# A change to a kernel

A Trainium2 kernel in raw Bass. Each change is traced through the code before it is run; then its result is given, and at the end why.

## The inputs

From the reference program:

~~~python
kernel_name = 'mk_seq_preln_d1_jaxref_r4_785af5'
~~~

The reference program's inputs, by name, type and shape:

~~~text
L0_attn_x: float32 [32, 512, 256]
L0_attn_Wq: float32 [256, 256]
L0_attn_Wk: float32 [256, 256]
L0_attn_Wv: float32 [256, 256]
L0_attn_Wu: float32 [256, 256]
L0_attn_bu: float32 [256]
L0_ffn_W_r: float32 [256, 256]
L0_ffn_W_k: float32 [256, 256]
L0_ffn_W_v: float32 [256, 256]
L0_ffn_mu_r: float32 [256]
L0_ffn_mu_k: float32 [256]
~~~

## The kernel

This version passes the check below. Parts that the changes do not touch are left out, as marked.

~~~python
from contextlib import ExitStack
import concourse.bass as bass
from concourse import mybir
ALU = mybir.AluOpType
ACT = mybir.ActivationFunctionType
AX = mybir.AxisListType
F32 = mybir.dt.float32
F32R = mybir.dt.float32r
BF16 = mybir.dt.bfloat16
P = 128
B, T, C = 32, 512, 256
H, D = 16, 16
HALF = D // 2
CB = C // P
TC = T // P
GH = 4
NG = H // GH
# ... lines 18 to 26 stand in the diff
FIRST, LAST = -3, B + 1
LOOP_FROM, LOOP_PAIRS = 2, 13
CONSTS = 7
LOOP_TO = LOOP_FROM + 2 * LOOP_PAIRS
class Seq:
    def __init__(self, add, i=None):
        self.add, self.i = add, i
    def plus(self, d):
        return Seq(self.add + d, self.i)
    def active(self):
        return self.i is not None or 0 <= self.add < B
    def index(self, eng):
        return self.add if self.i is None else eng.snap(self.i * 2 + self.add)
    def has(self, per, n):
        return self.i is not None or per * self.add + n > 0
    def count(self, per, n):
        if self.i is None:
            return min(max(per * self.add + n, 0), per * B)
# ... lines 45 to 51 stand in the diff
        def sem(name):
            return ctx.enter_context(nc.semaphore(name))
        ident = sb("ident", [P, P])
        WEIGHTS = ("q", "k", "v", "u", "r", "fk", "fv")
        w_hi = {n: sb("w_hi_" + n, [P, CB, C], F32R) for n in WEIGHTS}
        w_lo = {n: sb("w_lo_" + n, [P, CB, C], F32R) for n in WEIGHTS}
        cos_sb = sb("cos_sb", [P, T])
        sin_sb = sb("sin_sb", [P, T])
# ... lines 60 to 67 stand in the diff
        xnT_hi = sb("xnT_hi", [P, CB, T], F32R)
        xnT_lo = sb("xnT_lo", [P, CB, T], F32R)
        stats1 = sb("stats1", [P, TC, 6])
        mv1 = sb("mv1", [P, TC, 2])
        rs1 = sb("rs1", [P, TC])
        nm1 = sb("nm1", [P, TC])
        ve1 = sb("ve1", [P, TC])
# ... lines 75 to 84 stand in the diff
        y = [sb(f"y{n}", [P, TC, C]) for n in range(2)]
        yn = sb("yn", [P, TC, C])
        ynT = sb("ynT", [P, CB, T + 1])
        sums = ynT[:, 0, 1:T + 1]
        stats2 = sb("stats2", [P, TC, 6])
        mv2 = sb("mv2", [P, TC, 2])
        rs2 = sb("rs2", [P, TC])
        nm2 = sb("nm2", [P, TC])
        ve2 = sb("ve2", [P, TC])
        mean2 = sb("mean2", [P, TC])
        mixT = yn[:, :, :].rearrange("p (o c) d -> p o (c d)", o=CB)
        xrT = sb("xrT", [P, CB, T])
        r_hi = sb("r_hi", [P, CB, T], F32R)
        r_lo = sb("r_lo", [P, CB, T], F32R)
        f_hi = sb("f_hi", [P, CB, T], F32R)
        f_lo = sb("f_lo", [P, CB, T], F32R)
        gate = sb("gate", [P, TC, C])
        st_ps = ctx.enter_context(nc.psum_tensor("st_ps", [P, 2, T], F32))
        s_ps = ctx.enter_context(nc.psum_tensor("s_ps", [P, 2, T], F32))
        pv_ps = ctx.enter_context(nc.psum_tensor("pv_ps", [P, 2, T], F32))
        d_ps = ctx.enter_context(nc.psum_tensor("d_ps", [P, 2, T], F32))
        w_qk_in, w_in, c_in, ident_ok, const_ok = sem("w_qk_in"), sem("w_in"), sem("c_in"), sem("ident_ok"), sem("const_ok")
        wT_ready, w_hi_done, wT_done = sem("wT_ready"), sem("w_hi_done"), sem("wT_done")
        x_in, xres_in, parts_out, stack_in = sem("x_in"), sem("xres_in"), sem("parts_out"), sem("stack_in")
        mrow_in, attn_in, out_stored = sem("mrow_in"), sem("attn_in"), sem("out_stored")
        st_ready, s_ready, pv_done = sem("st_ready"), sem("s_ready"), sem("pv_done")
        xT_ready, qk_ready, v_ready = sem("xT_ready"), sem("qk_ready"), sem("v_ready")
# ... lines 112 to 118 stand in the diff
        f_hi_done, f_lo_done = sem("f_hi_done"), sem("f_lo_done")
        a_hi_done, a_lo_done = sem("a_hi_done"), sem("a_lo_done")
        relu_done, tanh_done = sem("relu_done"), sem("tanh_done")
        max_done, msplit = sem("max_done"), sem("msplit")
        ln1_stat, ln2_stat = sem("ln1_stat"), sem("ln2_stat")
        ln1_scale, ln2_scale = sem("ln1_scale"), sem("ln2_scale")
# ... lines 125 to 142 stand in the diff
        BANK = {job: k % 2 for job, k in NUMBER.items()}
        DENSE = ["O1", "V0", "V1", "XT", "WU0", "WU1", "Q0", "Q1", "YT", "K0", "K1", "FK0", "FK1", "R0", "R1", "O0"]
        MAX_T = {1: (0, 1), 5: (0, 2), 9: (0, 3), 13: (1, 0)}
        def bank_reader(b, n):
            while True:
                n -= 2
                if n < 0:
                    n += len(JOBS)
                    b = b.plus(-1)
                if b.i is None and b.add < FIRST:
                    return None
                _, d, _, done, per, k = JOBS[n]
                if b.plus(d).active():
                    return done, b.plus(d).count(per, k)
        def weight_bank(w):
            return (d_ps, st_ps, s_ps, pv_ps)[w // 2][:, w % 2, :]
        def steps(eng, body, first=FIRST):
            for b in range(first, LOOP_FROM):
                body(Seq(b), b % 2)
            with eng.Fori(0, LOOP_PAIRS) as i:
                for par in range(2):
                    body(Seq(LOOP_FROM + par, i), par)
            for b in range(LOOP_TO, LAST + 1):
# ... lines 166 to 174 stand in the diff
            sp.dma_start(xn[:, :, :], x[0].rearrange("(c p) d -> p c d", p=P)).then_inc(x_in, 16)
            for w, src in enumerate((wq, wk, wv, wu, w_r, w_k, w_v)):
                sp.dma_start(probs[:, w // GH, w % GH, :].rearrange("p (o c) -> p o c", o=CB),
                             src.rearrange("(o p) c -> p o c", p=P)).then_inc(w_qk_in if w < 2 else w_in, 16)
            sp.dma_start(cos_sb[:, :], cos_t).then_inc(c_in, 16)
            sp.dma_start(sin_sb[:, :], sin_t).then_inc(c_in, 16)
            sp.dma_start(bu_sb[:, :], bu.rearrange("(a c) -> a c", a=1).to_broadcast([P, C])).then_inc(c_in, 16)
            for n, mu in enumerate((mu_r, mu_k)):
                for o in range(CB):
                    sp.dma_start(mu_sb[:, n, o:o + 1],
                                 mu[o * P:(o + 1) * P].rearrange("(p a) -> p a", a=1)).then_inc(c_in, 16)
            def carry_wait(b):
                if b.i is not None:
                    sp.sem_inc(sp_passed, 1)
            def step(b, par):
                def store_out():
                    s = b.plus(-2)
                    if s.active():
                        n = s.index(sp)
                        sp.wait_ge(out_done, s.count(2, 2))
                        carry_wait(b)
                        sp.dma_start(out[n].rearrange("(c p) d -> p c d", p=P),
                                     gate[:, :, :]).then_inc(out_stored, 16)
                def load_stacks(go):
# ... lines 199 to 201 left out
                    if go == 0:
                        sp.wait_ge(parts_out, s.count(32, 32))
                        carry_wait(b)
# ... lines 205 to 218 stand in the diff
                    sp.wait_ge(attn_done, s.count(4, g + 1))
                    carry_wait(b)
                    if g == 0:
# ... lines 222 to 239 stand in the diff
                        if b.plus(-2).has(2, 2):
                            sp.wait_ge(out_done, b.plus(-2).count(2, 2))
                        carry_wait(b)
                        sp.dma_start(y[par][:, :, :], x[n].rearrange("(c p) d -> p c d", p=P)).then_inc(xres_in, 16)
                def load_x():
                    s = b.plus(3)
                    if s.active():
                        n = s.index(sp)
                        sp.wait_ge(xT_ready, b.plus(2).count(2, 2))
                        carry_wait(b)
                        sp.dma_start(xn[:, :, :], x[n].rearrange("(c p) d -> p c d", p=P)).then_inc(x_in, 16)
                def store_parts(s, half, t):
# ... lines 252 to 261 stand in the diff
                store_parts(b.plus(1), 1 - par, 1)
                load_stacks(0)
# ... lines 264 to 272 left out
                store_parts(b.plus(2), par, 0)
            steps(sp, step, FIRST + 1)
            sp.wait_ge(out_stored, 16 * B)
        @block.gpsimd
        def _(pool):
# ... lines 278 to 282 left out
            nc.gpsimd.memset(mhalf[:, :], -0.5).then_inc(const_ok, 1)
            pool.wait_ge(const_ok, 1)
            def step(b, par):
                def finish():
                    s = b.plus(-2)
                    if s.active():
                        for n in range(2):
                            pool.wait_ge(gated, s.count(2, n + 1))
                            t = gate[:, 2 * n:2 * n + 2, :]
                            nc.gpsimd.tensor_tensor(t, t, y[par][:, 2 * n:2 * n + 2, :], ALU.add).then_inc(out_done, 1)
                def add_bu():
                    s = b.plus(-1)
                    if s.active():
                        pool.wait_ge(xres_in, s.count(16, 16))
                        nc.gpsimd.tensor_tensor(y[1 - par][:, :, :], y[1 - par][:, :, :],
                                                bu_sb[:, :].rearrange("p (a c) -> p a c", a=1)
                                                .to_broadcast([P, TC, C]), ALU.add).then_inc(bu_added, 1)
                def rope_mults(t, r):
                    s = b.plus(2)
                    if s.active() and not first(s):
                        k = 6 * t + 2 * r
                        pool.wait_ge(qk_done, s.count(4, 2 * t + r + 1))
                        if r == 0:
                            if s.plus(-1).has(2, t + 1):
                                pool.wait_ge(sub2, s.plus(-1).count(2, t + 1))
                            nc.gpsimd.tensor_tensor(rot[:, t, 1, :], rope_t[:, 0, :], sin_sb[:, :],
                                                    ALU.mult).then_inc(rope_step, 1)
                            nc.gpsimd.tensor_tensor(rot[:, t, 0, :], rope_t[:, 0, :], cos_sb[:, :],
                                                    ALU.mult).then_inc(rope_step, 1)
                        else:
# ... lines 313 to 318 left out
                def rope_sums(t):
                    s = b.plus(2)
                    if s.active() and not first(s):
                        pool.wait_ge(rope_step, s.count(12, 6 * t + 3))
                        nc.gpsimd.tensor_tensor(rot[:, t, 1, :], rot[:, t, 1, :], rope_t[:, 0, :],
                                                ALU.add).then_inc(rope_step, 1)
# ... lines 325 to 340 stand in the diff
                    if s.active():
                        pool.wait_ge(ynT_done, s.count(2, o + 1))
                        if s.plus(-1).has(2, o + 1):
                            pool.wait_ge(r_lo_done, s.plus(-1).count(2, o + 1))
                        nc.gpsimd.tensor_tensor(xrT[:, o, :], ynT[:, o, 1:T + 1], ynT[:, o, 0:T],
                                                ALU.subtract).then_inc(diff_done, 1)
                def low_r(o):
                    s = b.plus(-1)
                    if s.active():
                        pool.wait_ge(r_hi_done, s.count(2, o + 1))
                        nc.gpsimd.tensor_tensor(r_lo[:, o, :], xrT[:, o, :], r_hi[:, o, :],
                                                ALU.subtract).then_inc(r_lo_done, 1)
                def low_a(o):
                    s = b.plus(-1)
                    if s.active():
                        pool.wait_ge(a_hi_done, s.count(2, o + 1))
                        nc.gpsimd.tensor_tensor(f_lo[:, o, :], attnT[:, o, :], f_hi[:, o, :],
                                                ALU.subtract).then_inc(a_lo_done, 1)
                def low_f(k, o):
                    s = b.plus(-1)
                    if s.active():
                        pool.wait_ge(f_hi_done, s.count(4, 2 * k + o + 1))
                        nc.gpsimd.tensor_tensor(f_lo[:, o, :], mixT[:, o, :], f_hi[:, o, :],
                                                ALU.subtract).then_inc(f_lo_done, 1)
# ... lines 365 to 374 left out
                        pool.wait_ge(relu_done, s.count(2, o + 1))
                        nc.gpsimd.tensor_tensor(mixT[:, o, :], mixT[:, o, :], mixT[:, o, :], ALU.mult).then_inc(ksq_done, 1)
# ... lines 377 to 383 stand in the diff
                rope_mults(0, 0)
                rope_mults(0, 1)
# ... lines 386 to 391 left out
                low_r(0)
                rope_mults(1, 1)
# ... lines 394 to 416 stand in the diff
        def _(act):
            def step(b, par):
                def v_evac(n):
                    s = b.plus(1)
                    if s.active():
                        act.wait_ge(v_ready, s.count(2, n + 1))
                        if b.plus(-1).has(UNITS, UNITS):
                            act.wait_ge(pv_done, b.plus(-1).count(UNITS, UNITS))
                        nc.scalar.activation(
                            v_ext[1 - par][:, 2 * n:2 * n + 2, 0:H * VW].rearrange("p c (h d) -> p c h d", h=H)[:, :, :, 0:D],
                            d_ps[:, BANK["V", n], :].rearrange("p (c h d) -> p c h d", c=2, h=H), ACT.Copy).then_inc(v_done, 1)
                def xT_evac(n):
                    s = b.plus(2)
                    if s.active():
                        act.wait_ge(xT_ready, s.count(2, n + 1))
                        if s.plus(-1).has(2, 2):
                            act.wait_ge(v_ready, s.plus(-1).count(2, 2))
                        nc.scalar.activation(xnT_hi[:, n, :], d_ps[:, BANK["XT", n], :], ACT.Copy).then_inc(xnT_done, 1)
                def yT_evac(n):
                    s = b.plus(-1)
                    if s.active():
# ... lines 438 to 440 left out
                        if b.has(NG, 1):
                            act.wait_ge(attn_done, b.count(NG, 1))
                        nc.scalar.activation(ynT[:, n, 1:T + 1], d_ps[:, BANK["YT", n], :], ACT.Copy).then_inc(ynT_done, 1)
                def norm1(c):
# ... lines 445 to 449 left out
                def norm2(n):
                    s = b.plus(-1)
                    if s.active():
                        act.wait_ge(ln2_scale, s.count(4, 2 * n + 2))
                        if s.plus(-1).has(4, 4):
                            act.wait_ge(f_lo_done, s.plus(-1).count(4, 4))
                        for c in (2 * n, 2 * n + 1):
                            nc.scalar.activation(yn[:, c, :], y[1 - par][:, c, :], ACT.Identity, scale=rs2[:, c:c + 1],
                                                 bias=nm2[:, c:c + 1]).then_inc(yn_done, 1)
                def qk_evac(t, r):
                    s = b.plus(2)
                    if s.active():
                        act.wait_ge(qk_ready, s.count(4, 2 * t + r + 1))
                        if s.has(12, 6 * t):
                            act.wait_ge(rope_step, s.count(12, 6 * t))
                        nc.scalar.activation(rope_t[:, r, :], d_ps[:, BANK["QK"[t], r], :],
                                             ACT.Copy).then_inc(qk_done, 1)
                def high(t):
                    s = b.plus(2)
                    if s.active():
                        act.wait_ge(rope_step, s.count(12, 6 * t + 6))
# ... lines 471 to 480 stand in the diff
                        act.wait_ge(k_ready, s.count(2, n + 1))
                        act.wait_ge(f_lo_done, s.count(4, n + 1))
                        nc.scalar.activation(mixT[:, n, :], d_ps[:, BANK["FK", n], :], ACT.Relu).then_inc(relu_done, 1)
                def high_r(o):
                    s = b.plus(-1)
                    if s.active():
                        act.wait_ge(shift_done, s.count(4, 3 + o))
                        if s.plus(-1).has(2, 2):
                            act.wait_ge(r_ready, s.plus(-1).count(2, 2))
                        nc.scalar.activation(r_hi[:, o, :], xrT[:, o, :], ACT.Copy).then_inc(r_hi_done, 1)
                def high_a(o):
                    s = b.plus(-1)
                    if s.active():
                        act.wait_ge(attn_in, s.count(64 * NG, 64 * 2 * (o + 1)))
                        if s.plus(-1).has(2, 2):
                            act.wait_ge(o_ready, s.plus(-1).count(2, 2))
                        nc.scalar.activation(f_hi[:, o, :], attnT[:, o, :], ACT.Copy).then_inc(a_hi_done, 1)
                def high_f(k, o):
# ... lines 499 to 507 left out
                    nc.scalar.activation(f_hi[:, o, :], mixT[:, o, :], ACT.Copy).then_inc(f_hi_done, 1)
                def tanh(n):
                    s = b.plus(-1)
                    if s.active():
                        act.wait_ge(r_ready, s.count(2, n + 1))
                        if s.has(16, 0):
# ... lines 514 to 520 stand in the diff
                          (6, 0): [(norm2, 0)], (6, 3): [(qk_evac, 0, 0)],
                          (7, 2): [(norm2, 1)], (7, 3): [(qk_evac, 0, 1)], (8, 2): [(yT_evac, 0)],
                          (8, 3): [(yT_evac, 1)], (9, 3): [(qk_evac, 1, 0)], (10, 0): [(high_f, 0, 0)],
                          (10, 1): [(high_f, 0, 1)], (11, 1): [(high, 0)], (10, 3): [(qk_evac, 1, 1)],
# ... lines 525 to 535 stand in the diff
                            n = GH * u + j
                            act.wait_ge(st_ready, b.count(SCORES, n + 1))
                            if j == 0:
                                if b.has(UNITS, u - SLOTS + 1):
                                    act.wait_ge(pv_done, b.count(UNITS, u - SLOTS + 1))
                            nc.scalar.activation(probs[:, u % SLOTS, j, :], st_ps[:, n % 2, :], ACT.Exp,
                                                 scale=float(D) ** -0.5).then_inc(exp_done, 1)
                        for f, *args in extras.get((u, j), []):
# ... lines 544 to 546 left out
        def _(dve):
            def turned_weight(w, name):
                dve.wait_ge(wT_ready, w + 1)
                src = weight_bank(w).rearrange("p (o i c) -> p o i c", o=CB, i=CB)
                scale = 0.5 if name == "fv" else 1.0
                def places(tile):
                    for o in range(CB):
                        for i in range(CB):
                            if name in ("q", "k"):
                                yield (src[:, o, i, :].rearrange("p (h i r) -> p r i h", i=HALF, r=2),
                                       tile[:, i, :].rearrange("p (r i h) -> p r i h", r=2, h=H)[:, :, :, o * 8:o * 8 + 8])
                            else:
                                yield src[:, o, i, :], tile[:, i, o * P:(o + 1) * P]
                for block, dst in places(w_hi[name]):
                    nc.vector.tensor_scalar(dst, block, scale, None, ALU.mult).then_inc(w_hi_done, 1)
                dve.wait_ge(w_hi_done, 4 * w + 4)
                for (block, dst), (_, high) in zip(places(w_lo[name]), places(w_hi[name])):
                    for r in range(2) if name in ("q", "k") else (slice(None),):
                        ins = nc.vector.scalar_tensor_tensor(out=dst[:, r], in0=block[:, r], scalar=scale,
                                                             in1=high[:, r], op0=ALU.mult, op1=ALU.subtract)
# ... lines 567 to 595 stand in the diff
                    blocks = sums.rearrange("p (k r) -> p k r", r=32)
                    if stage == 0:
                        dve.wait_ge(pv_done, s.count(UNITS, TC * (g + 1)))
                        if s.has(NG, g):
                            dve.wait_ge(attn_done, s.count(NG, g))
                        if g == 1 and s.plus(-1).has(4, 4):
                            dve.wait_ge(shift_done, s.plus(-1).count(4, 4))
                        nc.vector.transpose(sums, pv_ps[:, g % 2, :]).then_inc(norm_step, 1)
                    elif stage == 1:
                        dve.wait_ge(norm_step, s.count(3 * NG, 3 * g + 1))
                        nc.vector.reciprocal(inv[:, :], blocks[:, :, D]).then_inc(norm_step, 1)
                        dve.wait_ge(norm_step, s.count(3 * NG, 3 * g + 2))
                        nc.vector.tensor_tensor(blocks[:, :, 0:D], blocks[:, :, 0:D],
                                                inv[:, :].rearrange("p (k r) -> p k r", r=1)
                                                .to_broadcast([P, T // 32, D]), ALU.mult).then_inc(norm_step, 1)
                    else:
                        dve.wait_ge(norm_step, s.count(3 * NG, 3 * g + 3))
                        if s.has(64 * NG, 64 * g):
                            dve.wait_ge(attn_in, s.count(64 * NG, 64 * g))
                        nc.vector.transpose(attn[:, :], sums).then_inc(attn_done, 1)
                def residual(n):
# ... lines 617 to 623 left out
                    nc.vector.tensor_tensor(t, d_ps[:, BANK["WU", n], :], t, ALU.add).then_inc(res_done, 1)
# ... lines 625 to 648 left out
                def stats2_of(n, stage):
                    s = b.plus(-1)
                    if s.active():
                        if stage == 0:
                            dve.wait_ge(res_done, s.count(2, n + 1))
                        layer_stats(s, n, stage, ln2_stat, y[1 - par], stats2, mv2, ve2, mean2, yn_done)
                def split_xnT(n):
                    s = b.plus(2)
                    if s.active():
                        dve.wait_ge(xnT_done, s.count(2, n + 1))
                        nc.vector.tensor_tensor(xnT_lo[:, n, :], d_ps[:, BANK["XT", n], :], xnT_hi[:, n, :],
                                                ALU.subtract).then_inc(xnT_split, 1)
                def shift(n, o):
# ... lines 662 to 667 left out
                    dst = (xrT, mixT)[n]
                    nc.vector.scalar_tensor_tensor(out=dst[:, o, :], in0=xrT[:, o, :], in1=ynT[:, o, 0:T],
                                                   scalar=mu_sb[:, n, o:o + 1], op0=ALU.mult,
                                                   op1=ALU.add).then_inc(shift_done, 1)
                def gate_v(s, n):
                    if s.active():
                        dve.wait_ge(o_ready, s.count(2, n + 1))
                        dve.wait_ge(tanh_done, s.count(2, n + 1))
                        t = gate[:, 2 * n:2 * n + 2, :].rearrange("p c d -> p (c d)")
                        nc.vector.scalar_tensor_tensor(out=t, in0=t, scalar=1.0, in1=d_ps[:, BANK["O", n], :],
                                                       op0=ALU.add, op1=ALU.mult).then_inc(gated, 1)
                def first_rope(t):
                    if not first(b.plus(2)):
                        return
                    k = 6 * t
                    dve.wait_ge(qk_done, 2 * t + 1)
                    nc.vector.tensor_tensor(rot[:, t, 1, :], rope_t[:, 0, :], sin_sb[:, :], ALU.mult).then_inc(rope_step, 1)
                    nc.vector.tensor_tensor(rot[:, t, 0, :], rope_t[:, 0, :], cos_sb[:, :], ALU.mult).then_inc(rope_step, 1)
                    dve.wait_ge(rope_step, k + 2)
                    dve.wait_ge(qk_done, 2 * t + 2)
                    nc.vector.tensor_tensor(rope_t[:, 0, :], rope_t[:, 1, :], cos_sb[:, :], ALU.mult).then_inc(rope_step, 1)
                    dve.wait_ge(rope_step, k + 3)
                    nc.vector.tensor_tensor(rope_t[:, 1, :], rope_t[:, 1, :], sin_sb[:, :], ALU.mult).then_inc(rope_step, 1)
                    nc.vector.tensor_tensor(rot[:, t, 1, :], rot[:, t, 1, :], rope_t[:, 0, :], ALU.add).then_inc(rope_step, 1)
# ... lines 692 to 708 stand in the diff
                          (1, 3): [(normalise, prev, 3, 2)],
                          (2, 1): [(split_max, b, 1, 0)], (2, 2): [(split_max, b, 1, 1)],
# ... lines 711 to 722 left out
                          (13, 3): [(stats1_of, 1, 0)], (14, 0): [(stats1_of, 1, 1)],
                          (14, 1): [(split_max, nxt, 0, 0)], (14, 2): [(split_max, nxt, 0, 1)],
# ... lines 725 to 733 stand in the diff
                        for f, *args in extras.get((u, qc), []):
                            f(*args)
# ... lines 736 to 744 left out
        def _(pe):
            pe.wait_ge(ident_ok, 2)
            pe.wait_ge(w_qk_in, 16 * 2)
            for w in range(7):
                if w == 2:
                    pe.wait_ge(w_in, 16 * 5)
                src = probs[:, w // GH, w % GH, :].rearrange("p (o c) -> p o c", o=CB)
                for o in range(CB):
                    for i in range(CB):
                        ins = nc.tensor.transpose(weight_bank(w)[:, (o * CB + i) * P:(o * CB + i + 1) * P],
                                                  src[:, o, i * P:(i + 1) * P], ident[:, :])
                ins.then_inc(wT_ready, 1)
            pe.wait_ge(wT_done, 2)
            def step(b, par):
                def score_T(u, j):
# ... lines 760 to 785 stand in the diff
                    g, c = divmod(u, TC)
                    pe.wait_ge(exp_done, s.count(SCORES, GH * (u + 1)))
                    if u == 0:
                        pe.wait_ge(v_done, s.count(2, 2))
# ... lines 790 to 796 stand in the diff
                def open_bank(name, n):
                    free = bank_reader(b, NUMBER[name, n])
# ... lines 799 to 801 left out
                def row_max_T(s, g):
                    if not s.active():
                        return
                    pe.wait_ge(max_done, s.count(SCORES, GH * TC * (g + 1)))
                    w = GH * TC
                    bank = open_bank("M", g)
                    nc.tensor.transpose(bank[0:w, 0:P], mx[:, g * w:(g + 1) * w], ident[:, :]).then_inc(mt_ready, 1)
                def turn(s, name, n, src, src_done, done):
# ... lines 810 to 813 left out
                    for c in range(TC):
                        ins = nc.tensor.transpose(bank[:, c * P:(c + 1) * P], src[:, c, n * P:(n + 1) * P], ident[:, :])
                    ins.then_inc(done, 1)
                def products(bank, w, x, first, last):
# ... lines 818 to 845 left out
                def dense(u, half):
# ... lines 847 to 857 left out
                    elif name[:-1] == "V":
                        token_rows(b.plus(1), "V", int(name[-1]), half, weight("v"), (xnT_hi, xnT_lo),
                                   xnT_split, 2, 2, v_ready)
                    elif name[:-1] == "WU":
                        token_rows(prev, "WU", int(name[-1]), half, weight("u"), (f_hi, f_lo), a_lo_done, 2, 2, wu_ready)
                    elif name[:-1] == "R":
                        token_rows(prev, "R", int(name[-1]), half, weight("r"), (r_hi, r_lo), r_lo_done, 2, 2, r_ready)
                    elif name[:-1] == "O":
                        token_rows(b.plus(-2) if name == "O1" else prev, "O", int(name[-1]), half, weight("fv"), (f_hi, f_lo), f_lo_done, 4, 4, o_ready)
                for u in range(UNITS):
                    for j in range(GH):
                        score_T(u, j)
                        score(u, j)
                        if j in (1, 2):
                            dense(u, j - 1)
                    if u == 0:
                        values(b.plus(-1), 1 - par, UNITS - 1)
                    else:
                        values(b, par, u - 1)
                    if u in MAX_T:
                        d, g = MAX_T[u]
                        row_max_T(b.plus(d), g)
# ... lines 880 to 886 stand in the diff
def kernel(**inputs):
    import numpy as np
    import concourse.bacc as bacc
    from concourse.bass_utils import run_bass_kernel_spmd
    half = C // 2
    theta = (np.float32(1.0) / np.float32(10000.0) ** (np.arange(half, dtype=np.float32) / np.float32(half))).astype(np.float32)
    angle = np.arange(T, dtype=np.float32)[None, :] * theta[:, None]
    order = np.arange(half).reshape(H, HALF).T.reshape(-1)
# ... lines 895 to 897 left out
    for name, a in [(n, inputs[n]) for n in _INS] + list(tables.items()):
        a = np.ascontiguousarray(a)
        arrays[f"in_{name}_dram"] = a
        args.append(nc.dram_tensor(f"in_{name}_dram", a.shape, mybir.dt.from_np(a.dtype), kind="ExternalInput").ap())
    args.append(nc.dram_tensor("out_0_dram", (B, T, C), F32, kind="ExternalOutput").ap())
# ... lines 903 to 905 left out
~~~

## The check

Each version is built for the chip and then run in the instruction-level simulator with its race detector on. The run must end, and the outputs must be finite and agree with the reference within bounds. A version can fail by a data race, a semaphore race, a deadlock, NaN or inf, wrong values, a read of memory that it has not written, or a refusal by the build. The simulator fills memory that was never written with NaN and refuses most reads of bytes that still belong to an earlier tile.

## Change 1, to the kernel above

~~~diff
--- before.py
+++ after.py
@@ -18,9 +18,10 @@
 UNITS = NG * TC
 SCORES = UNITS * GH
 LEAD = 7
-COPIES = 6
+COPIES = 3
 SROWS = COPIES * D
-MROWS = 3
+MROWS = 2
+PAIRS = H // 2
 VW = D + 1
 SLOTS = 2
 EPS = 1e-5
@@ -45,7 +46,7 @@
         assert per * self.add + n > 0
         return self.i * (2 * per) + (per * self.add + n)
 def layer_kernel(nc, x, wq, wk, wv, wu, bu, w_r, w_k, w_v, mu_r, mu_k, cos_t, sin_t, out):
-    scratch = nc.dram_tensor("parts_scratch", [2, 2, 3 * D, H * T], BF16)
+    scratch = nc.dram_tensor("parts_scratch", [2, 2, 2 * D, H * T], F32)
     with ExitStack() as ctx:
         def sb(name, shape, dt=F32):
             return ctx.enter_context(nc.sbuf_tensor(name, shape, dt))
@@ -60,8 +61,8 @@
         bu_sb = sb("bu_sb", [P, C])
         mhalf = sb("mhalf", [P, 2])
         mu_sb = sb("mu_sb", [P, 2, CB])
-        q_st = [sb(f"q_st{n}", [P, H, T], BF16) for n in range(2)]
-        k_st = [sb(f"k_st{n}", [P, H, T], BF16) for n in range(2)]
+        q_st = [sb(f"q_st{n}", [P, PAIRS, T], F32R) for n in range(2)]
+        k_st = [sb(f"k_st{n}", [P, PAIRS, T], F32R) for n in range(2)]
         v_ext = [sb(f"v_ext{n}", [P, TC, H * VW + 32 - VW]) for n in range(2)]
         probs = sb("probs", [P, SLOTS, GH, T])
         xn = sb("xn", [P, TC, C])
@@ -75,10 +76,9 @@
         mean1 = sb("mean1", [P, TC])
         rope_t = sb("rope_t", [P, 2, T])
         rot = sb("rot", [P, 2, 2, T])
-        parts = sb("parts", [P, 2, 3, 2, T], BF16)
+        parts = sb("parts", [P, 2, 2, 2, T], F32R)
         mx = sb("mx", [P, H * TC])
-        mres = sb("mres", [GH * TC, P])
-        mparts = sb("mparts", [GH * TC, MROWS, P], BF16)
+        mparts = sb("mparts", [GH * TC, MROWS, P], F32R)
         inv = sb("inv", [P, T // 32])
         attn = sb("attn", [P, T])
         attnT = sb("attnT", [P, CB, T])
@@ -112,7 +112,7 @@
         mt_ready, wu_ready, yT_ready = sem("mt_ready"), sem("wu_ready"), sem("yT_ready")
         k_ready, r_ready, o_ready = sem("k_ready"), sem("r_ready"), sem("o_ready")
         exp_done, xn_done, xnT_done = sem("exp_done"), sem("xn_done"), sem("xnT_done")
-        v_done, hi_done, lo_done = sem("v_done"), sem("hi_done"), sem("lo_done")
+        v_done, hi_done = sem("v_done"), sem("hi_done")
         yn_done, ynT_done = sem("yn_done"), sem("ynT_done")
         xnT_split = sem("xnT_split")
         r_hi_done, r_lo_done = sem("r_hi_done"), sem("r_lo_done")
@@ -125,18 +125,18 @@
         norm_step, attn_done = sem("norm_step"), sem("attn_done")
         res_done, gated = sem("res_done"), sem("gated")
         qk_done, rope_step = sem("qk_done"), sem("rope_step")
-        sub1, sub2 = sem("sub1"), sem("sub2")
+        sub2 = sem("sub2")
         bu_added, diff_done, shift_done = sem("bu_added"), sem("diff_done"), sem("shift_done")
         ksq_done, out_done = sem("ksq_done"), sem("out_done")
         dve_passed, sp_passed = sem("dve_passed"), sem("sp_passed")
-        JOBS = [("O", -2, 1, gated, 2, 2), ("V", 1, 0, v_done, 2, 1), ("M", 0, 1, msplit, 16, 6),
+        JOBS = [("O", -2, 1, gated, 2, 2), ("V", 1, 0, v_done, 2, 1), ("M", 0, 1, msplit, 8, 4),
                 ("V", 1, 1, v_done, 2, 2), ("XT", 2, 0, xnT_split, 2, 1), ("XT", 2, 1, xnT_split, 2, 2),
-                ("WU", -1, 0, res_done, 2, 1), ("WU", -1, 1, res_done, 2, 2), ("M", 0, 2, msplit, 16, 10),
+                ("WU", -1, 0, res_done, 2, 1), ("WU", -1, 1, res_done, 2, 2), ("M", 0, 2, msplit, 8, 6),
                 ("Q", 2, 0, qk_done, 4, 1), ("Q", 2, 1, qk_done, 4, 2),
                 ("YT", -1, 0, ynT_done, 2, 1), ("YT", -1, 1, ynT_done, 2, 2),
-                ("K", 2, 0, qk_done, 4, 3), ("M", 0, 3, msplit, 16, 14), ("K", 2, 1, qk_done, 4, 4),
+                ("K", 2, 0, qk_done, 4, 3), ("M", 0, 3, msplit, 8, 8), ("K", 2, 1, qk_done, 4, 4),
                 ("FK", -1, 0, relu_done, 2, 1), ("FK", -1, 1, relu_done, 2, 2),
-                ("R", -1, 0, tanh_done, 2, 1), ("M", 1, 0, msplit, 16, 2), ("R", -1, 1, tanh_done, 2, 2),
+                ("R", -1, 0, tanh_done, 2, 1), ("M", 1, 0, msplit, 8, 2), ("R", -1, 1, tanh_done, 2, 2),
                 ("O", -1, 0, gated, 2, 1)]
         assert len(JOBS) % 2 == 0
         NUMBER = {(name, n): k for k, (name, _, n, *_) in enumerate(JOBS)}
@@ -166,9 +166,14 @@
                 body(Seq(b), b % 2)
         def first(s):
             return s.i is None and s.add == 0
-        def row_max_at(b, u):
-            h = u + LEAD
-            return (b, h) if h < H else (b.plus(1), h - H)
+        def head_at(p):
+            return p // 2 + PAIRS * (p % 2)
+        def row_max_at(b, u, j):
+            n = GH * (u + LEAD) + j
+            return (b, n) if n < SCORES else (b.plus(1), n - SCORES)
+        def max_place(n):
+            pair, half, qc = n // 8, 1 - n % 2, n % 8 // 2
+            return half, pair, qc
         block = ctx.enter_context(nc.Block())
         @block.sync
         def _(sp):
@@ -205,14 +210,18 @@
                         if b.plus(-1).has(SCORES, SCORES):
                             sp.wait_ge(st_ready, b.plus(-1).count(SCORES, SCORES))
                     n = 1 - par
-                    q_src, k_src = scratch[n, 0], scratch[n, 1]
-                    for part, copies, row in ((0, 3, 0),) if go == 0 else ((1, 2, 3 * D), (2, 1, 5 * D)):
-                        rows = q_src[part * D:(part + 1) * D, :]
-                        rep = bass.AP(rows.tensor, rows.offset, [[0, copies]] + [list(a) for a in rows.ap])
-                        sp.dma_start(q_st[n][row:row + copies * D, :, :].rearrange("p h t -> p (h t)"),
-                                     rep).then_inc(stack_in, 16)
-                        sp.dma_start(k_st[n][row:row + copies * D, :, :].rearrange("p h t -> p (h t)"),
-                                     k_src[0:copies * D, :]).then_inc(stack_in, 16)
+                    for half in range(2):
+                        row, cols = 64 * half, slice(half * PAIRS * T, (half + 1) * PAIRS * T)
+                        high_q = scratch[n, 0][0:D, cols]
+                        twice = bass.AP(high_q.tensor, high_q.offset, [[0, 2]] + [list(a) for a in high_q.ap])
+                        if go == 0:
+                            pieces = ((q_st[n], row, 2 * D, twice), (k_st[n], row, 2 * D, scratch[n, 1][0:2 * D, cols]))
+                        else:
+                            pieces = ((q_st[n], row + 2 * D, D, scratch[n, 0][D:2 * D, cols]),
+                                      (k_st[n], row + 2 * D, D, scratch[n, 1][0:D, cols]))
+                        for dst, at, count, src in pieces:
+                            sp.dma_start(dst[at:at + count, :, :].bitcast(F32).rearrange("p h t -> p (h t)"),
+                                         src).then_inc(stack_in, 16)
                 def move_attn(s, g):
                     if not s.active():
                         return
@@ -222,18 +231,20 @@
                         if s.plus(-1).has(2, 2):
                             sp.wait_ge(wu_ready, s.plus(-1).count(2, 2))
                     for j in range(GH):
-                        row = (g * GH + j) * D
+                        row = head_at(g * GH + j) * D
                         sp.dma_start(attnT[row % P:row % P + D, row // P, :],
                                      attn[32 * j:32 * j + D, :]).then_inc(attn_in, 16)
                 def move_max(s, g):
                     if not s.active():
                         return
-                    sp.wait_ge(msplit, s.count(16, 4 * g + 4))
+                    sp.wait_ge(msplit, s.count(8, 2 * g + 2))
                     dst = q_st[(s.add) % 2]
-                    for m in range(MROWS):
-                        sp.dma_start(dst[SROWS + m:SROWS + m + 1, g * GH:(g + 1) * GH, :]
-                                     .rearrange("p h (c t) -> p (h c) t", c=TC),
-                                     mparts[:, m, :]).then_inc(mrow_in, 16)
+                    for half in range(2):
+                        for m in range(MROWS):
+                            row = 64 * half + SROWS + m
+                            sp.dma_start(dst[row:row + 1, 2 * g:2 * g + 2, :].bitcast(F32)
+                                         .rearrange("p h (c t) -> p (h c) t", c=TC),
+                                         mparts[half * 2 * TC:(half + 1) * 2 * TC, m, :].bitcast(F32)).then_inc(mrow_in, 16)
                 def load_residual():
                     if b.active():
                         n = b.index(sp)
@@ -252,10 +263,10 @@
                     if s.active():
                         sp.wait_ge(sub2, s.count(2, t + 1))
                         carry_wait(b)
-                        if s.plus(-2).has(96, 96):
-                            sp.wait_ge(stack_in, s.plus(-2).count(96, 96))
-                        sp.dma_start(scratch[half, t].rearrange("(k r i) (h c) -> (i h) (k r) c", k=3, r=2, h=H),
-                                     parts[:, t, :, :, :].rearrange("p k r c -> p (k r) c")).then_inc(parts_out, 16)
+                        if s.plus(-2).has(128, 128):
+                            sp.wait_ge(stack_in, s.plus(-2).count(128, 128))
+                        sp.dma_start(scratch[half, t].rearrange("(k r i) (h c) -> (i h) (k r) c", k=2, r=2, h=H),
+                                     parts[:, t, :, :, :].bitcast(F32).rearrange("p k r c -> p (k r) c")).then_inc(parts_out, 16)
                 move_attn(b.plus(-1), 3)
                 move_max(b, 1)
                 store_out()
@@ -325,16 +336,11 @@
                         pool.wait_ge(rope_step, s.count(12, 6 * t + 4))
                         nc.gpsimd.tensor_tensor(rot[:, t, 0, :], rot[:, t, 0, :], rope_t[:, 1, :],
                                                 ALU.subtract).then_inc(rope_step, 1)
-                def rest1(t):
+                def low_parts(t):
                     s = b.plus(2)
                     if s.active() and not first(s):
                         pool.wait_ge(hi_done, s.count(2, t + 1))
-                        nc.gpsimd.tensor_tensor(rot[:, t, :, :], rot[:, t, :, :], parts[:, t, 0, :, :],
-                                                ALU.subtract).then_inc(sub1, 1)
-                def rest2(s, t):
-                    if s.active() and not first(s):
-                        pool.wait_ge(lo_done, s.count(2, t + 1))
-                        nc.gpsimd.tensor_tensor(parts[:, t, 2, :, :], rot[:, t, :, :], parts[:, t, 1, :, :],
+                        nc.gpsimd.tensor_tensor(parts[:, t, 1, :, :], rot[:, t, :, :], parts[:, t, 0, :, :],
                                                 ALU.subtract).then_inc(sub2, 1)
                 def difference(o):
                     s = b.plus(-1)
@@ -377,7 +383,6 @@
                 finish()
                 add_bu()
                 low_a(0)
-                rest2(b.plus(1), 1)
                 low_a(1)
                 for n in range(2):
                     scales(b.plus(-1), n, ln2_stat, ln2_scale, ve2, mean2, rs2, nm2)
@@ -394,23 +399,23 @@
                 square(0)
                 low_r(1)
                 scales(b.plus(3), 0, ln1_stat, ln1_scale, ve1, mean1, rs1, nm1)
-                rest1(0)
+                low_parts(0)
                 square(1)
                 low_f(1, 0)
                 low_f(1, 1)
                 scales(b.plus(3), 1, ln1_stat, ln1_scale, ve1, mean1, rs1, nm1)
                 rope_sums(1)
-                rest2(b.plus(2), 0)
-                rest1(1)
+                low_parts(1)
             step(Seq(FIRST), FIRST % 2)
             for n in range(2):
-                pool.wait_ge(const_ok, 2 * n + 1)
+                pool.wait_ge(const_ok, 3 * n + 1)
                 nc.gpsimd.memset(v_ext[n][:, :, :], 1.0).then_inc(const_ok, 1)
-                pool.wait_ge(const_ok, 2 * n + 2)
-                nc.gpsimd.memset(k_st[n][SROWS:SROWS + MROWS, :, :], 1.0).then_inc(const_ok, 1)
-            pool.wait_ge(const_ok, 5)
+                for half in range(2):
+                    pool.wait_ge(const_ok, 3 * n + 2 + half)
+                    nc.gpsimd.memset(k_st[n][64 * half + 32:64 * half + 64, :, :].bitcast(F32), 1.0).then_inc(const_ok, 1)
+            pool.wait_ge(const_ok, 7)
             nc.gpsimd.memset(ynT[:, :, 0:1], 0.0).then_inc(const_ok, 1)
-            pool.wait_ge(const_ok, 6)
+            pool.wait_ge(const_ok, 8)
             pool.wait_ge(c_in, 16 * CONSTS)
             steps(pool, step, FIRST + 1)
         @block.scalar
@@ -471,10 +476,6 @@
                         if s.plus(-1).has(32, 32):
                             act.wait_ge(parts_out, s.plus(-1).count(32, 32))
                         nc.scalar.activation(parts[:, t, 0, :, :], rot[:, t, :, :], ACT.Copy).then_inc(hi_done, 1)
-                def middle(s, t):
-                    if s.active():
-                        act.wait_ge(sub1, s.count(2, t + 1))
-                        nc.scalar.activation(parts[:, t, 1, :, :], rot[:, t, :, :], ACT.Copy).then_inc(lo_done, 1)
                 def relu(n):
                     s = b.plus(-1)
                     if s.active():
@@ -514,7 +515,7 @@
                             act.wait_ge(out_stored, s.count(16, 0))
                         nc.scalar.activation(gate[:, 2 * n:2 * n + 2, :].rearrange("p c d -> p (c d)"),
                                              d_ps[:, BANK["R", n], :], ACT.Tanh, scale=0.5).then_inc(tanh_done, 1)
-                extras = {(0, 0): [(norm1, 0)], (0, 2): [(norm1, 1)], (1, 0): [(middle, b.plus(1), 1)],
+                extras = {(0, 0): [(norm1, 0)], (0, 2): [(norm1, 1)],
                           (1, 2): [(high_a, 0)], (1, 3): [(v_evac, 0)],
                           (2, 0): [(norm1, 2)], (2, 1): [(norm1, 3)], (2, 3): [(v_evac, 1)],
                           (3, 1): [(high_a, 1)], (3, 2): [(xT_evac, 0)], (3, 3): [(xT_evac, 1)],
@@ -525,11 +526,7 @@
                           (11, 0): [(high_r, 0)], (11, 3): [(relu, 0)], (12, 0): [(high_r, 1)],
                           (12, 3): [(relu, 1)], (13, 1): [(high_f, 1, 0)], (13, 3): [(tanh, 0)],
                           (14, 0): [(high_f, 1, 1)], (14, 3): [(tanh, 1)],
-                          (15, 0): [(middle, b.plus(2), 0)], (15, 2): [(high, 1)]}
-                if first(b.plus(2)):
-                    extras[15, 3] = [(middle, b.plus(2), 1)]
-                elif first(b.plus(1)):
-                    del extras[1, 0]
+                          (15, 2): [(high, 1)]}
                 for u in range(UNITS):
                     for j in range(GH):
                         if b.active():
@@ -567,29 +564,25 @@
                 ins.then_inc(wT_done, 1)
             def step(b, par):
                 def row_max(u, qc):
-                    s, h = row_max_at(b, u)
-                    if s.active():
-                        n = h * TC + qc
+                    s, n = row_max_at(b, u, qc)
+                    if s.active():
+                        half, pair, chunk = max_place(n)
+                        col = GH * TC * (pair // 2) + 2 * TC * half + TC * (pair % 2) + chunk
                         dve.wait_ge(s_ready, s.count(SCORES, n + 1))
-                        nc.vector.tensor_reduce(mx[:, n:n + 1], s_ps[:, n % 2, :], AX.X, ALU.max).then_inc(max_done, 1)
+                        nc.vector.tensor_reduce(mx[:, col:col + 1], s_ps[:, n % 2, :], AX.X, ALU.max).then_inc(max_done, 1)
                 def split_max(s, g, half):
                     if not s.active():
                         return
                     m = d_ps[0:GH * TC, BANK["M", g], 0:P]
                     if half == 0:
                         dve.wait_ge(mt_ready, s.count(4, g + 1))
-                        if s.has(48 * NG, 48 * g):
-                            dve.wait_ge(mrow_in, s.count(48 * NG, 48 * g))
+                        if s.has(64 * NG, 64 * g):
+                            dve.wait_ge(mrow_in, s.count(64 * NG, 64 * g))
                         nc.vector.tensor_scalar(mparts[:, 0, :], m, -1.0, None, ALU.mult).then_inc(msplit, 1)
-                        dve.wait_ge(msplit, s.count(16, 4 * g + 1))
-                        nc.vector.scalar_tensor_tensor(out=mres[:, :], in0=m, scalar=-1.0, in1=mparts[:, 0, :],
+                    else:
+                        dve.wait_ge(msplit, s.count(8, 2 * g + 1))
+                        nc.vector.scalar_tensor_tensor(out=mparts[:, 1, :], in0=m, scalar=-1.0, in1=mparts[:, 0, :],
                                                        op0=ALU.mult, op1=ALU.subtract).then_inc(msplit, 1)
-                    else:
-                        dve.wait_ge(msplit, s.count(16, 4 * g + 2))
-                        nc.vector.tensor_copy(mparts[:, 1, :], mres[:, :]).then_inc(msplit, 1)
-                        dve.wait_ge(msplit, s.count(16, 4 * g + 3))
-                        nc.vector.tensor_tensor(mparts[:, 2, :], mres[:, :], mparts[:, 1, :],
-                                                ALU.subtract).then_inc(msplit, 1)
                 def normalise(s, g, stage):
                     if not s.active():
                         return
@@ -692,17 +685,12 @@
                     dve.wait_ge(rope_step, k + 4)
                     nc.vector.tensor_tensor(rot[:, t, 0, :], rot[:, t, 0, :], rope_t[:, 1, :],
                                             ALU.subtract).then_inc(rope_step, 1)
-                def first_rest(t, part):
+                def first_low(t):
                     if not first(b.plus(2)):
                         return
-                    if part == 0:
-                        dve.wait_ge(hi_done, t + 1)
-                        nc.vector.tensor_tensor(rot[:, t, :, :], rot[:, t, :, :], parts[:, t, 0, :, :],
-                                                ALU.subtract).then_inc(sub1, 1)
-                    else:
-                        dve.wait_ge(lo_done, t + 1)
-                        nc.vector.tensor_tensor(parts[:, t, 2, :, :], rot[:, t, :, :], parts[:, t, 1, :, :],
-                                                ALU.subtract).then_inc(sub2, 1)
+                    dve.wait_ge(hi_done, t + 1)
+                    nc.vector.tensor_tensor(parts[:, t, 1, :, :], rot[:, t, :, :], parts[:, t, 0, :, :],
+                                            ALU.subtract).then_inc(sub2, 1)
                 prev, nxt = b.plus(-1), b.plus(1)
                 extras = {(0, 0): [(gate_v, b.plus(-2), 0)], (0, 3): [(gate_v, b.plus(-2), 1)],
                           (1, 0): [(normalise, prev, 3, 0)], (1, 1): [(normalise, prev, 3, 1)],
@@ -725,9 +713,9 @@
                           (15, 0): [(normalise, b, 2, 0)], (15, 1): [(normalise, b, 2, 1)],
                           (15, 3): [(normalise, b, 2, 2)]}
                 if first(b.plus(2)):
-                    extras[5, 0] = [(first_rope, 0), (first_rope, 1), (first_rest, 0, 0)]
+                    extras[5, 0] = [(first_rope, 0), (first_rope, 1), (first_low, 0)]
                     extras[7, 3] = extras.pop((8, 3)) + extras.pop((9, 1)) + extras.pop((13, 3)) + extras.pop((14, 0))
-                    extras[8, 0] = [(first_rest, 0, 1), (first_rest, 1, 0), (first_rest, 1, 1)]
+                    extras[8, 0] = [(first_low, 1)]
                 for u in range(UNITS):
                     for qc in range(TC):
                         row_max(u, qc)
@@ -760,26 +748,29 @@
                     if not b.active():
                         return
                     g, c = divmod(u, TC)
-                    n, h = GH * u + j, GH * g + j
+                    n, p = GH * u + j, GH * g + j
+                    row, slot = 64 * (p % 2), p // 2
                     if c == 0 and j == 0:
-                        pe.wait_ge(mrow_in, b.count(48 * NG, 48 * (g + 1)))
+                        pe.wait_ge(mrow_in, b.count(64 * NG, 64 * (g + 1)))
                     if b.has(SCORES, n - 1):
                         pe.wait_ge(exp_done, b.count(SCORES, n - 1))
-                    nc.tensor.matmul(st_ps[:, n % 2, :], k_st[par][0:SROWS + MROWS, h, c * P:(c + 1) * P],
-                                     q_st[par][0:SROWS + MROWS, h, :], start=True, stop=True).then_inc(st_ready, 1)
-                def score(u, qc):
-                    s, h = row_max_at(b, u)
-                    if not s.active():
-                        return
-                    n, half = h * TC + qc, s.add % 2
+                    nc.tensor.matmul(st_ps[:, n % 2, :],
+                                     k_st[par][row:row + SROWS + MROWS, slot, c * P:(c + 1) * P],
+                                     q_st[par][row:row + SROWS + MROWS, slot, :], start=True, stop=True).then_inc(st_ready, 1)
+                def score(u, j):
+                    s, n = row_max_at(b, u, j)
+                    if not s.active():
+                        return
+                    half, slot, qc = max_place(n)
+                    row, at = 64 * half, s.add % 2
                     if n == 0:
-                        pe.wait_ge(stack_in, s.count(96, 96))
+                        pe.wait_ge(stack_in, s.count(128, 128))
                         if first(s):
                             pe.wait_ge(wT_done, 7)
                     if s.has(SCORES, n - 1):
                         pe.wait_ge(max_done, s.count(SCORES, n - 1))
-                    nc.tensor.matmul(s_ps[:, n % 2, :], q_st[half][0:SROWS, h, qc * P:(qc + 1) * P],
-                                     k_st[half][0:SROWS, h, :], start=True, stop=True).then_inc(s_ready, 1)
+                    nc.tensor.matmul(s_ps[:, n % 2, :], q_st[at][row:row + SROWS, slot, qc * P:(qc + 1) * P],
+                                     k_st[at][row:row + SROWS, slot, :], start=True, stop=True).then_inc(s_ready, 1)
                 def values(s, half, u):
                     if not s.active():
                         return
@@ -790,7 +781,7 @@
                     if c == 0 and s.has(3 * NG, 3 * g - 5):
                         pe.wait_ge(norm_step, s.count(3 * NG, 3 * g - 5))
                     for j in range(GH):
-                        h = GH * g + j
+                        h = head_at(GH * g + j)
                         ins = nc.tensor.matmul(pv_ps[32 * j:32 * j + 32, g % 2, :], v_ext[half][:, c, VW * h:VW * h + 32],
                                                probs[:, u % SLOTS, j, :], start=(c == 0), stop=(c == TC - 1))
                     ins.then_inc(pv_done, 1)
@@ -880,7 +871,7 @@
             for b in range(FIRST, -1):
                 step(Seq(b), b % 2)
             pe.wait_ge(wT_done, 4)
-            pe.wait_ge(const_ok, 6)
+            pe.wait_ge(const_ok, 8)
             steps(pe, step, -1)
 _INS = ["L0_attn_x", "L0_attn_Wq", "L0_attn_Wk", "L0_attn_Wv", "L0_attn_Wu", "L0_attn_bu",
         "L0_ffn_W_r", "L0_ffn_W_k", "L0_ffn_W_v", "L0_ffn_mu_r", "L0_ffn_mu_k"]
~~~

### Trace

1. The hunks, in order.
- Constants: SROWS 96→48, MROWS 3→2, PAIRS 8.
- `scratch` becomes 2·D rows of F32.
- `q_st`/`k_st` become [128, 8, 512] F32R; `parts` and `mparts` F32R; `mres` dropped.
- Semaphores `lo_done` and `sub1` dropped; `msplit` counts 8 per batch in JOBS.
- `head_at`, `row_max_at`, `max_place` map heads and scores.
- SP: `load_stacks`, `move_attn` rows, `move_max`, `store_parts`.
- Pool: `low_parts`, larger memsets, `const_ok` to 8.
- ACT: `middle` removed.
- DVE: `row_max` columns, `split_max`, `first_low`.
- PE: `score_T`, `score`, head order in `values`, `const_ok` 8.

2. Space. Per partition a stack was 16·512·2 = 16384 B and is now 8·512·4 = 16384 B. `parts` was 2·3·2·512·2 = 12288 B and is 2·2·2·512·4 = 16384 B. `mres` (512 B) goes, and `mparts` goes from 768 B to 1024 B. Growth is under 4 KiB; the total cannot be formed from the printed lines.

3. Stack contents. Scratch rows 0..15 are the high part and 16..31 the low. q rows are high, high (`twice`), low; k rows are `scratch[n, 1][0:2 * D, cols]` = high, low, then high. The product is hh + hl + lh. Columns of half 1 start at head 8, so slot s of half f holds head s + 8f. `head_at(p)` = p//2 + 8·(p%2) agrees: p = 5 gives head 10, slot 2, rows 64.. .

4. Counts. `load_stacks` makes four DMAs per go, eight in all: 128, matching `s.count(128, 128)`. `move_max` makes 2·2 DMAs: 64 per group, matching 64·NG. `msplit` is 2 per group: g = 1 reaches 4, and JOBS says 4. `const_ok`: 1 after `mhalf`, then n = 0 waits 1, 2, 3 and n = 1 waits 4, 5, 6, then 7 before `ynT`, ending at 8. All meet.

5. Maximum placement. n = 13: pair 1, half 0, qc 2; col = 0 + 0 + 4 + 2 = 6. After transposition mparts row 6 lies in rows 0..7 for half 0, and the DMA to slots 2g, 2g+1 splits it as (1, 2). n = 63: pair 7, half 0, qc 3, col = 48 + 0 + 4 + 3 = 55, in group 3. The transpose of group g waits for 16(g+1) maxima, exactly pairs 2g and 2g+1. Correct.

6. PE row tiles. Could two row tiles write one bank together? `score_T` uses row 64·(p%2) and bank n%2; both follow j, so st bank 0 always comes from rows 0.. and bank 1 from 64.. . `score` has half 1 − n%2, with s bank n%2, likewise fixed. The Trainium skill's PSUM page warns of collisions between row tiles on the same bank; the bank split avoids that here. K = 50 fits within a 64-row region starting at 0 or 64.

7. Operands. DVE `scalar_tensor_tensor` in `split_max` has one PSUM input and one SBUF input, which is allowed. DMAs see F32 on both sides, by bitcast or as declared, so no cast arises. Memsets start at partitions 32 and 96.

8. Do the larger memsets overlap a load? They cover k rows 32..63 and 96..127, while go 1 of `load_stacks` writes 32..47 and 96..111. Formerly rows 96..98 were disjoint from 0..95. For batch 0, `first_rope` and `first_low` run on DVE, so `sub2` and `parts_out` show no dependency on Pool's memsets; PE waits `const_ok` 8 only before its step −1. SP would be ordered if `load_x` (waiting for XT of batch 1, issued by PE after that wait) precedes go 1 in its step. That order is in the left-out lines, so this place stays open.

9. Attention rows. `move_attn` now uses `row = head_at(g * GH + j) * D`. Group 0 is p = 0..3, heads 0, 8, 1, 9: rows 0, 128, 16, 144. Group 3 is p = 12..15, heads 6, 14, 7, 15: rows 96, 224, 112, 240. Each group therefore writes both `attnT[:, 0, :]` and `attnT[:, 1, :]`. Before, groups 0 and 1 filled o = 0 and groups 2 and 3 filled o = 1.

10. Who reads these? `high_a(o)` waits `attn_in, s.count(64 * NG, 64 * 2 * (o + 1))`. For s = 0, o = 0 the wait is 128: eight DMAs, groups 0 and 1 only. It then reads all 128 partitions of `attnT[:, 0, :]`. Those groups bring heads 0..3, partitions 0..63. Partitions 64..127 come from groups 2 and 3 (heads 4..7). The diff does not touch this wait.

11. Does program order rescue it? ACT runs `high_a(0)` at (1, 2) of the next step. Group 3 is normalised on DVE at (1, 0), (1, 1), (1, 3); SP's `move_attn(b.plus(-1), 3)` waits for `attn_done` of that last stage. ACT at (1, 2) has waited only for `st_ready` up to n = 6. Could that imply (1, 3) on DVE? `score_T` n = 6 needs `exp_done` and `mrow_in` of group 0, neither derived from the normalisation of the previous batch's group 3. The other wait, `o_ready`, concerns the preceding batch. Hence the group 3 DMAs into partitions 96..127 of o = 0 are unordered with ACT's read. `low_a(0)` reads the same slice after `a_hi_done` only, so it is exposed too.

12. For batch 0 the read may meet bytes never written (NaN); for later batches, old heads. `high_a(1)` waits 256 and is sound. `move_attn` at g = 0 waits `wu_ready` of the preceding batch for both halves, so the write side against older readers is closed.

13. Weighing: the `attnT` read is unordered with the group 3 writes for every batch on any schedule, visible in printed lines. The memset overlap is a second possible race. A read of memory not yet written in the first batch, or wrong values, are consequences of the same missing order. The forecast is a data race reported on `attnT`, with a read of memory not yet written as the nearest alternative.

Verdict before the run: it fails with a data race (chance of passing: 4 in 100).

### Result

The version was refused by the build.

~~~text
AssertionError: ran out of SBUF while allocating tensor gate (dt.float32[128, 4, 256]); need 4096B, have 1472B (base=227872, top=229344)
  line 894, in kernel: layer_kernel(nc, *args)
  line 101, in layer_kernel: gate = sb("gate", [P, TC, C])
  line 52, in sb: return ctx.enter_context(nc.sbuf_tensor(name, shape, dt))
~~~

## Trying a fix

The build ran out of SBUF: `gate` needs 4·256·4 = 4096 B and 1472 B remain, a shortfall of 2624 B. Per partition the change adds 4096 B in `parts` and 256 B in `mparts` and drops 512 B of `mres`: net 3840 B, so 1216 B were spare before. The turning line is `parts = sb("parts", [P, 2, 2, 2, T], F32R)`. A repair must free 2624 B while keeping F32R. q and k pass through `parts` in turn, so one 8192 B slot serves both, provided `high(1)` waits for the store of t = 0; the stacks offer no such turn. One later fault is mended too, steps 9 to 11's `high_a` wait, and step 8's k-row memset, left open there, is one that SP now awaits.

~~~diff
--- before.py
+++ after.py
@@ -77,5 +77,5 @@
         rope_t = sb("rope_t", [P, 2, T])
         rot = sb("rot", [P, 2, 2, T])
-        parts = sb("parts", [P, 2, 2, 2, T], F32R)
+        parts = sb("parts", [P, 2, 2, T], F32R)
         mx = sb("mx", [P, H * TC])
         mparts = sb("mparts", [GH * TC, MROWS, P], F32R)
@@ -211,4 +211,6 @@
                             sp.wait_ge(st_ready, b.plus(-1).count(SCORES, SCORES))
                     n = 1 - par
+                    if first(s):
+                        sp.wait_ge(const_ok, 8)
                     for half in range(2):
                         row, cols = 64 * half, slice(half * PAIRS * T, (half + 1) * PAIRS * T)
@@ -267,5 +269,5 @@
                             sp.wait_ge(stack_in, s.plus(-2).count(128, 128))
                         sp.dma_start(scratch[half, t].rearrange("(k r i) (h c) -> (i h) (k r) c", k=2, r=2, h=H),
-                                     parts[:, t, :, :, :].bitcast(F32).rearrange("p k r c -> p (k r) c")).then_inc(parts_out, 16)
+                                     parts[:, :, :, :].bitcast(F32).rearrange("p k r c -> p (k r) c")).then_inc(parts_out, 16)
                 move_attn(b.plus(-1), 3)
                 move_max(b, 1)
@@ -341,5 +343,5 @@
                     if s.active() and not first(s):
                         pool.wait_ge(hi_done, s.count(2, t + 1))
-                        nc.gpsimd.tensor_tensor(parts[:, t, 1, :, :], rot[:, t, :, :], parts[:, t, 0, :, :],
+                        nc.gpsimd.tensor_tensor(parts[:, 1, :, :], rot[:, t, :, :], parts[:, 0, :, :],
                                                 ALU.subtract).then_inc(sub2, 1)
                 def difference(o):
@@ -474,7 +476,7 @@
                     if s.active():
                         act.wait_ge(rope_step, s.count(12, 6 * t + 6))
-                        if s.plus(-1).has(32, 32):
-                            act.wait_ge(parts_out, s.plus(-1).count(32, 32))
-                        nc.scalar.activation(parts[:, t, 0, :, :], rot[:, t, :, :], ACT.Copy).then_inc(hi_done, 1)
+                        if s.has(32, 16 * t):
+                            act.wait_ge(parts_out, s.count(32, 16 * t))
+                        nc.scalar.activation(parts[:, 0, :, :], rot[:, t, :, :], ACT.Copy).then_inc(hi_done, 1)
                 def relu(n):
                     s = b.plus(-1)
@@ -493,5 +495,5 @@
                     s = b.plus(-1)
                     if s.active():
-                        act.wait_ge(attn_in, s.count(64 * NG, 64 * 2 * (o + 1)))
+                        act.wait_ge(attn_in, s.count(64 * NG, 64 * NG))
                         if s.plus(-1).has(2, 2):
                             act.wait_ge(o_ready, s.plus(-1).count(2, 2))
@@ -690,5 +692,5 @@
                         return
                     dve.wait_ge(hi_done, t + 1)
-                    nc.vector.tensor_tensor(parts[:, t, 1, :, :], rot[:, t, :, :], parts[:, t, 0, :, :],
+                    nc.vector.tensor_tensor(parts[:, 1, :, :], rot[:, t, :, :], parts[:, 0, :, :],
                                             ALU.subtract).then_inc(sub2, 1)
                 prev, nxt = b.plus(-1), b.plus(1)
~~~

Freeing 8192 B leaves `gate` 5568 B over its need. The count 32·s + 16·t is exact, since the t = 1 store follows `hi_done` and `sub2`. The main risk is a deadlock: ACT at (15, 2) now awaits the store at the end of SP's step, whose preceding lines are partly left out; group 2's (15, 3) stage should still proceed. ACT at (1, 2) awaits DVE's (1, 3), which needs no later exponent. A hidden F32R fault is also possible. Chance of passing: 71 in 100.

The patched version passed the check.

The run confirms that the patched version builds and passes; it was not run on a chip. The patch cures the fault by sharing `parts`, and gives up the overlap of the t = 0 store with `high(1)`. The forecast guessed at left-out SP lines, and the run ended without a deadlock. The `high_a` and `const_ok` waits were not tested alone, so no run shows that either is necessary. The printed lines argue for the first; the second may add more order than needed.

## Why change 1 failed

The deciding rule is capacity: all tensors held at once must fit in a partition. The Trainium skill's SBUF page gives 224 KiB active and about 208 KiB usable after the DMA-descriptor scratch. Every `sb(...)` tensor stays allocated until the `ExitStack` closes, so dead time between uses frees nothing by itself. Before the change only a small spare margin after `gate` protected the kernel.

On a chip. The build refuses this version, so no program exists and nothing reaches a chip.

The trace in hindsight. Step 2 went wrong where it says "the total cannot be formed from the printed lines." Its growth figure holds. Each `sb(...)` line is printed, in the kernel or as diff context. Their plain sizes up to `f_lo` add to 211136 B. With `gate` that is 215232 B, above about 208 KiB even before padding. The kernel before the change adds to 211392 B, only about 1,400 B under (the build's own figures leave 1216 B), so the growth of 3840 B could not fit.

Steps 8 to 12 followed run-time orders of a program that was never built. The missing order on `attnT` is sound on the printed lines, but no run showed a race there. Step 11 is wrong that ACT at (1, 2) "has waited only for `st_ready`": at (1, 0) it also waits for `pv_done` of every unit of the previous batch, and the waits in `norm1` are left out. The `pv_done` wait does not close the gap, because DVE normalises group 3 only after those products. The patched version makes `high_a` wait for all four groups and makes SP wait for `const_ok`, so its pass does not show whether either race would have been reported. Whether the wider memset of step 8 needed the added wait stays undecided, because it rests on left-out SP lines.

To carry over. When a change widens a dtype or adds a tensor in a kernel that nearly fills SBUF, add up every allocation in bytes per partition against about 208 KiB before tracing any semaphore. A growth under 4 KiB can exceed the slack.
